# A change to a kernel

A Trainium2 kernel in raw Bass. Each change is traced through the code before it is run; then its result is given, and at the end why.

## The inputs

The reference program's inputs, by name, type and shape:

~~~text
x: float32 [128, 64, 128]
adj: float32 [128, 64, 64]
L0_gnn_W1: float32 [128, 64]
L0_gnn_b1: float32 [128]
L0_gnn_W2: float32 [128, 128]
L0_gnn_b2: float32 [128]
L0_gnn_Wa: float32 [128, 128]
L0_gnn_Wd1: float32 [128, 128]
L0_gnn_bd1: float32 [128]
L0_gnn_Wd2: float32 [128, 128]
L0_gnn_bd2: float32 [128]
L1_gnn_W: float32 [128, 128]
L1_gnn_b_lin: float32 [128]
L1_gnn_att_w1: float32 [128, 256]
L1_gnn_att_b1: float32 [128]
L1_gnn_att_w2: float32 [1, 128]
L1_gnn_att_b2: float32 [1]
L1_gnn_mlp_w1: float32 [128, 256]
L1_gnn_mlp_b1: float32 [128]
L1_gnn_mlp_w2: float32 [128, 128]
L1_gnn_mlp_b2: float32 [128]
L2_gnn_W: float32 [128, 128]
L2_gnn_b: float32 [128]
L3_gnn_W_msg: float32 [256, 128]
L3_gnn_W_upd: float32 [256, 128]
~~~

## The kernel

This version passes the check below. Parts that the changes do not touch are left out, as marked.

~~~python
from contextlib import ExitStack
import concourse.bass as bass
import numpy as np
from concourse import mybir
F32 = mybir.dt.float32
I32 = mybir.dt.int32
ALU = mybir.AluOpType
ACT = mybir.ActivationFunctionType
AX = mybir.AxisListType.X
P = 128
GRAPHS, NODES = 128, 64
NG = 64
CUTOFF = 5.0
TILES = GRAPHS // 2
PAIRS = NODES * NODES
BANK = 512
GT = 8
GROUPS = TILES // GT
GB = GT * P // BANK
CHAINS = 8 // (2 * GB)
LN2 = float(np.log(2.0))
OFFSETS = np.linspace(0.0, CUTOFF, NG, dtype=np.float32)
COEFF = float(np.float32(-0.5) / ((OFFSETS[1] - OFFSETS[0]) * (OFFSETS[1] - OFFSETS[0])))
EXP_CAP = 2.0 ** 60
MIN_NORM = 1e-15
MAX_NORM = 1.0 - 0.004
ONE_LESS = 1.0 - 1e-7
SMALL_SQ = 1.0 / 64
LN_EPS = 1e-5
class Chain:
    def __init__(self, nc, sem, name):
        self.nc, self.sem, self.done = nc, sem(name), 0
        self.signals = {kind: sem(name + "_" + kind) for kind in ("load", "late", "store", "side")}
        self.signalled = {kind: 0 for kind in self.signals}
        self.first = []
        self.steps, self.per_turn = None, None
    def put(self, engine, emit, kind=None, at=0, first=None):
        at += self.done
        for s, count in [(self.sem, at)] * bool(at) + [(self.signals[k], n) for k, n in first]:
            engine.wait_ge(s, count)
        if kind is None:
            emit().then_inc(self.sem, 1)
        else:
            emit(self.signals[kind])
    def step(self, engine, emit):
        first, self.first = self.first, []
        if self.steps is None:
            self.put(engine, emit, first=first)
            self.done += 1
        else:
            self.steps.append((engine, emit, None, self.count, first))
            self.count += 1
    def beside(self, kind, engine, emit, signals):
        if self.steps is None:
            self.put(engine, emit, kind, first=self.first)
        else:
            self.steps.append((engine, emit, kind, self.count, self.first))
        self.signalled[kind] += signals
    def side(self, engine, emit, after=False):
        kept = self.first
        if after:
            self.through("side")
        self.beside("side", engine, lambda s: emit().then_inc(s, 1), 1)
        self.first = kept
    def transfer(self, kind, pairs):
        self.beside(kind, self.nc.sync, lambda s: [self.nc.sync.dma_start(dst, src).then_inc(s, 16)
                                                   for dst, src in pairs], 16 * len(pairs))
    def through(self, kind):
        self.first = self.first + [(kind, self.signalled[kind])]
    def write(self, body, turn, n):
        before = dict(self.signalled)
        self.steps, self.count = [], 0
        body(turn, n)
        steps, self.steps = self.steps, None
        self.per_turn = {kind: self.signalled[kind] - before[kind] for kind in before}
        self.signalled = before
        return steps
def loop_together(turns, chains, body):
    for turn in range(turns):
        lists = [c.write(body, turn, n) for n, c in enumerate(chains)]
        for steps in zip(*lists):
            for c, (engine, emit, kind, at, first) in zip(chains, steps):
                c.put(engine, emit, kind, at, first)
        for c in chains:
            c.done += c.count
            for kind in c.signalled:
                c.signalled[kind] += c.per_turn[kind]
def build(nc, t, out):
    V, A, PE, GP, SP = nc.vector, nc.scalar, nc.tensor, nc.gpsimd, nc.sync
    ctx = ExitStack()
    with ctx:
        def sem(name):
            return ctx.enter_context(nc.semaphore(name))
        def sb(name, shape, dt=F32, where=ctx):
            return where.enter_context(nc.sbuf_tensor(name, shape, dt))
        def dram(name, shape):
            return nc.dram_tensor(name, shape, F32, kind="Internal").ap()
        PS = ctx.enter_context(nc.psum_tensor("PS", [P, 8, BANK], F32))
        def tiles(ap):
            return ap.rearrange("(t p) d -> p t d", p=P)
        x_in = tiles(t["x"].rearrange("b n d -> (b n) d"))
        x_out = tiles(out.rearrange("b n d -> (b n) d"))
        adj_pairs = t["adj"].rearrange("b i j -> b (i j)")
        adj_rows = tiles(t["adj"].rearrange("b i j -> (b i) j"))
        adjT_rows = tiles(t["adjT"].rearrange("b j i -> (b j) i"))
        adj_sq = dram("adj_sq", [GRAPHS, PAIRS])
        x1_d = dram("x1_d", [GRAPHS * NODES, P])
        h_d = dram("h_d", [GRAPHS * NODES, P])
        hw_d = dram("hw_d", [GRAPHS * NODES, P])
        hs_d = dram("hs_d", [GRAPHS * NODES, P])
        att_d = dram("att_d", [GRAPHS * NODES, NODES])
        chains = [Chain(nc, sem, f"chain_{n}") for n in range(CHAINS)]
        cur = [chains[0], 0]
        def v(emit): cur[0].step(V, emit)
        def a(emit): cur[0].step(A, emit)
        def pe(emit): cur[0].step(PE, emit)
        def gp(emit): cur[0].step(GP, emit)
        def together(body):
            def one(turn, n):
                cur[0], cur[1] = chains[n], n
                body(turn * CHAINS + n, n)
            loop_together(GROUPS // CHAINS, chains, one)
            cur[0], cur[1] = chains[0], 0
            for c in chains:
                c.through("side")
                if c.signalled["store"]:
                    c.through("store")
                c.step(SP, lambda: SP.nop())
        def load(pairs):
            cur[0].transfer("load", pairs)
            cur[0].through("load")
        def store(pairs): cur[0].transfer("store", pairs)
        def stored(): cur[0].through("store")
        def beside(): cur[0].through("side")
        def const(name, shape):
            return sb(name, shape)
        W = {n: const("w_" + n, [P, P]) for n in
             ("WaT", "W2T", "Wd1T", "Wd2T", "WT", "Wm1LT", "Wm1RT", "Wm2T", "Wg", "Wmsg_s", "Wmsg_r", "Wub", "WsT", "WrT")}
# ... lines 139 to 141 left out
        w2sel = const("w2sel", [P, 64])
        cols = {n: const("c_" + n, [P, 1]) for n in
                ("b1", "b2", "b2l", "bd1", "bd1l", "att_b1", "mlp_b1", "att_w2", "att_b2", "off", "hb2")}
        rows = {n: const("r_" + n, [P, P]) for n in ("bd2", "hb", "mlp_b2", "L2_b")}
        ident = const("ident", [P, P])
        ones = const("ones", [P, NODES])
        big = sb("big", [P, TILES * P + NODES])
# ... lines 149 to 156 left out
        gp(lambda: GP.affine_select(out=ident[:], in_=ident[:], compare_op=ALU.not_equal, fill=1.0,
                                    base=0, pattern=[[-1, P]], channel_multiplier=1))
        gp(lambda: GP.memset(ones[:], 1.0))
        gp(lambda: GP.memset(big[:, TILES * P:], 0.0))
        gp(lambda: GP.memset(w2sel[:], 0.0))
        gp(lambda: GP.iota(off_i[0:NG, :], [[0, 1]], base=0, channel_multiplier=1))
        gp(lambda: GP.iota(off_i[NG:P, :], [[0, 1]], base=0, channel_multiplier=1))
        def column(ap):
            return ap.rearrange("(p o) -> p o", o=1)
        def across(ap):
            return ap.rearrange("(o n) -> o n", o=1).broadcast_to([P, ap.shape[0]])
        load([
            (W["WaT"][:], t["WaT"]), (W["W2T"][:], t["W2T"]), (W["Wd1T"][:], t["Wd1T"]),
# ... lines 170 to 175 left out
            (W1two[0:NG, :], t["W1T"]), (W1two[NG:P, :], t["W1T"]),
            (cols["b1"][:], column(t["L0_gnn_b1"])), (cols["b2"][:], column(t["L0_gnn_b2"])),
            (cols["bd1"][:], column(t["L0_gnn_bd1"])), (cols["att_b1"][:], column(t["L1_gnn_att_b1"])),
            (cols["mlp_b1"][:], column(t["L1_gnn_mlp_b1"])),
            (cols["att_w2"][:], t["L1_gnn_att_w2"].rearrange("o p -> p o")),
            (cols["att_b2"][:], across(t["L1_gnn_att_b2"])),
            (rows["bd2"][:], across(t["L0_gnn_bd2"])), (rows["hb"][:], across(t["L1_gnn_b_lin"])),
            (rows["mlp_b2"][:], across(t["L1_gnn_mlp_b2"])), (rows["L2_b"][:], across(t["L2_gnn_b"])),
        ])
        early = ExitStack()
        ad = sb("ad", [P, PAIRS], where=early)
        chains[0].transfer("late", [(ad[:], adj_pairs)])
        v(lambda: V.tensor_copy(w2sel[:, 32:33], cols["att_w2"][:]))
        v(lambda: V.tensor_copy(cols["off"][:], off_i[:]))
        v(lambda: V.tensor_scalar(cols["off"][:], cols["off"][:], -CUTOFF, 1.0 / (NG - 1), ALU.mult, ALU.mult))
        v(lambda: V.tensor_scalar(cols["bd1l"][:], cols["bd1"][:], -LN2, None, ALU.add))
        v(lambda: V.tensor_scalar(cols["att_b2"][:], cols["att_b2"][:], 0.5, None, ALU.mult))
        pe(lambda: PE.transpose(PS[:, 0, 0:P], W["Wmsg_s"][:], ident[:]))
        pe(lambda: PE.transpose(PS[:, 1, 0:P], W["Wmsg_r"][:], ident[:]))
        v(lambda: V.tensor_copy(W["WsT"][:], PS[:, 0, 0:P]))
        v(lambda: V.tensor_copy(W["WrT"][:], PS[:, 1, 0:P]))
        v(lambda: V.memset(tmpc[:], -LN2))
        pe(lambda: PE.matmul(PS[:, 2, 0:8], W["W2T"][:], tmpc[:], start=True, stop=True))
        v(lambda: V.tensor_tensor(cols["b2l"][:], cols["b2"][:], PS[:, 2, 0:1], ALU.add))
        pe(lambda: PE.matmul(PS[:, 0, 0:P], W["WsT"][:], W["Wub"][:], start=True, stop=True))
        pe(lambda: PE.matmul(PS[:, 1, 0:P], W["WrT"][:], W["Wub"][:], start=True, stop=True))
        v(lambda: V.tensor_copy(W3[:, 0:P], PS[:, 0, 0:P]))
        v(lambda: V.tensor_copy(W3[:, 2 * P:3 * P], PS[:, 1, 0:P]))
        def ts(o, i, s1, op0, s2=None, op1=None):
            if op1 is None:
                v(lambda: V.tensor_scalar(o, i, s1, None, op0))
            else:
                v(lambda: V.tensor_scalar(o, i, s1, s2, op0, op1))
        def tt(o, x, y, op):
            v(lambda: V.tensor_tensor(o, x, y, op))
        def stt(o, x, s, y, op0, op1):
            v(lambda: V.scalar_tensor_tensor(o, x, s, y, op0, op1))
        def recip(o, i):
            v(lambda: V.reciprocal(o, i))
        def act(o, i, f, scale=1.0, bias=0.0):
            a(lambda: A.activation(o, i, f, bias=bias, scale=scale))
        def rsum(o, i):
            v(lambda: V.tensor_reduce(o, i, AX, ALU.add))
        def series(o, q):
            ts(o, q, 1.0 / 11, ALU.mult)
            for d in (9, 7, 5, 3):
                stt(o, o, 1.0 / d, q, ALU.add, ALU.mult)
            ts(o, o, 1.0, ALU.add)
        def artanh_over(o, q, z, ratio, m, w):
            act(w, ratio, ACT.Ln)
            ts(m, z, 0.1, ALU.max)
            recip(m, m)
            stt(w, w, 0.5, m, ALU.mult, ALU.mult)
            series(o, q)
            tt(w, w, o, ALU.subtract)
            ts(m, q, SMALL_SQ, ALU.is_ge)
            tt(w, w, m, ALU.mult)
            tt(o, o, w, ALU.add)
        def artanh(o, z, q, ratio, m, w):
            ts(m, z, -1.0, ALU.mult, 1.0, ALU.add)
            recip(m, m)
            stt(ratio, z, 1.0, m, ALU.add, ALU.mult)
            tt(q, z, z, ALU.mult)
            artanh_over(o, q, z, ratio, m, w)
            tt(o, o, z, ALU.mult)
# ... lines 241 to 256 left out
        def bc(col):
            return col.unsqueeze(2).broadcast_to([P, GT, P])
        def brow(row):
            return row[:].unsqueeze(1).broadcast_to([P, GT, P])
        def flat(buf):
            return buf[:].rearrange("p t d -> p (t d)")
        def S(n):
            return smalls[cur[1]][:, n, :]
        def place(n, width=P):
            first = (2 * cur[1] + n) * GB
            return PS[:, first:first + GB * width // P, :].rearrange("p b (t d) -> p (b t) d", d=width)
        def columns(n):
            return place(n).rearrange("p t d -> p (t d)")
        def norm_relu(X, XC, SQ, H, extra=None, read_beside=False):
            rsum(S(0), X[:])
            ts(S(0), S(0), 1.0 / P, ALU.mult)
# ... lines 273 to 281 left out
            stt(H[:], XC[:], 0.0, bc(S(1)), ALU.max, ALU.mult)
        def turn_tiles(SRC, n, DST, beside=False):
            to = place(n)
            def go():
                for k in range(GT):
                    last = PE.transpose(to[:, k, :], SRC[:, k, :], ident[:])
                return last
# ... lines 289 to 294 left out
            act(flat(DST), columns(n), ACT.Copy)
        def wide(at, parts, beside=False):
            to = columns(at)
            def go():
                for c in range(GB):
                    for n, (w, cols_of) in enumerate(parts):
                        last = PE.matmul(to[:, c * BANK:(c + 1) * BANK], w, cols_of(c),
                                         start=n == 0, stop=n == len(parts) - 1)
                return last
            if beside:
                cur[0].side(PE, go, after=True)
            else:
                pe(go)
        def half(buf):
            return lambda c: flat(buf)[:, c * BANK:(c + 1) * BANK]
        def per_tile(n, lhs, rhs, width=P):
            region = place(n, width)
            def go():
                for k in range(GT):
                    last = PE.matmul(region[:, k, :], lhs(k), rhs(k), start=True, stop=True)
                return last
            pe(go)
            return region
        def ssp(o, i, bias, bias_l):
            act(o, i, ACT.Exp, bias=bias)
            ts(o, o, EXP_CAP, ALU.min)
            act(o, o, ACT.Ln, scale=0.5, bias=half_col[:])
            stt(o, i, bias_l, o, ALU.add, ALU.max)
        v(lambda: V.memset(half_col[:], 0.5))
        def squares(o, X, SQ):
            act(SQ[:], X[:], ACT.Square)
            rsum(o, SQ[:])
        def side(o, x, y, op):
            cur[0].side(GP, lambda: GP.tensor_tensor(o, x, y, op))
        def buffers(names, tag, where, width=P):
            return [[sb(f"{n}{tag}{c}", [P, GT, width], where=where) for n in names] for c in range(CHAINS)]
        with ExitStack() as c1:
            bufs = buffers(("X", "XC", "SQ", "H", "HT"), "1", c1)
            def prepare(g, n):
                X, XC, SQ, H, HT = bufs[n]
                load([(X[:], x_in[:, bass.ds(g * GT, GT), :])])
                norm_relu(X, XC, SQ, H, read_beside=True)
                turn_tiles(H, 0, HT, beside=True)
                wide(1, [(W["WaT"][:], half(HT))], beside=True)
                rf, sums = rfT[:, bass.ds(g * (GT * P), GT * P)], columns(1)
                cur[0].side(A, lambda: A.activation(rf, sums, ACT.Copy), after=True)
            for c in chains:
                c.side(SP, lambda: SP.nop())
            for c in chains[1:]:
                c.step(SP, lambda: SP.nop())
            together(prepare)
        early.close()
        nc.all_engine_barrier()
        yT = sb("yT", [P, TILES * P])
        with ExitStack() as c2:
            filter_stage(nc, c2, PS, adj_pairs, adj_sq, rfT, yT, W1two, W["W2T"], cols)
        nc.all_engine_barrier()
        U = big[:, 0:TILES * NODES].rearrange("p (t j) -> p t j", j=NODES)
        VT = big[:, TILES * NODES:2 * TILES * NODES].rearrange("p (t j) -> p t j", j=NODES)
        VP = sb("VP", [P, TILES, NODES])
        with ExitStack() as c3:
            bufs = buffers(("X", "XC", "SQ", "H", "HT", "MX"), "3", c3)
            pair_bufs = buffers(("y2", "a1", "den", "n1", "q", "z", "m", "w", "T", "oy"), "q", c3, NODES)
            def between(g, n):
                X, XC, SQ, H, HT, MX = bufs[n]
                y2, a1, den, n1, q, z, m, w, T, oy = (x[:] for x in pair_bufs[n])
                nodes = bass.ds(g * GT, GT)
                stored()
                cur[0].transfer("late", [(X[:], x_in[:, nodes, :])])
                to = columns(0)
                pe(lambda: [PE.matmul(to[:, c * BANK:(c + 1) * BANK], W["Wd1T"][:],
                                      yT[:, bass.ds(g * (GT * P) + c * BANK, BANK)],
                                      start=True, stop=True) for c in range(GB)][-1])
                ssp(flat(HT), columns(0), cols["bd1"][:], cols["bd1l"][:])
                cur[0].through("late")
                side(X[:], X[:], brow(rows["bd2"]), ALU.add)
                y3 = per_tile(1, lambda k: HT[:, k, :], lambda k: W["Wd2T"][:])
                beside()
                tt(X[:], y3, X[:], ALU.add)
                store([(tiles(x1_d)[:, nodes, :], X[:])])
                norm_relu(X, XC, SQ, H)
                side(SQ[:], H[:], H[:], ALU.mult)
                turn_tiles(H, 0, HT)
# ... lines 378 to 380 left out
                rsum(S(2), SQ[:])
                side(XC[:], MX[:], brow(rows["hb"]), ALU.mult)
                squares(S(3), MX, SQ)
                act(S(5), S(2), ACT.Sqrt)
# ... lines 385 to 418 left out
                tt(H[:], H[:], bc(S(19)), ALU.mult)
                turn_tiles(H, 0, HT, beside=True)
                squares(S(20), H, SQ)
                x2, x2_1 = S(20), S(21)
                v(lambda: V.tensor_copy(x2_all[:, nodes], x2))
                ts(x2_1, x2, -1.0, ALU.mult, 1.0, ALU.add)
                ts(S(22), x2, -2.0, ALU.mult, 1.0, ALU.add)
# ... lines 426 to 433 left out
                series(S(25), S(24))
                tt(S(25), S(25), S(23), ALU.mult)
                tt(S(25), S(25), x2_1, ALU.mult)
                cs = S(25)
                v(lambda: V.tensor_copy(cs_all[:, nodes], cs))
                beside()
                r = per_tile(0, lambda k: HT[:, k, :], lambda k: WrlT[:], 2 * P)
                act(XC[:], r[:, :, 0:P], ACT.Copy)
                tt(SQ[:], r[:, :, P:2 * P], bc(cs), ALU.mult)
                store([(tiles(h_d)[:, nodes, :], H[:]), (tiles(hw_d)[:, nodes, :], XC[:]),
                       (tiles(hs_d)[:, nodes, :], SQ[:])])
                act(MX[:], HT[:], ACT.Square)
                first = 2 * GB * cur[1]
                def dots():
                    for k in range(GT):
                        for b in range(2):
                            ri = slice(b * NODES, (b + 1) * NODES)
                            cj = slice(k * NODES, (k + 1) * NODES)
                            PE.matmul(PS[ri, first, cj], HT[:, k, ri], HT[:, k, ri], start=True, stop=True)
                            last = PE.matmul(PS[ri, first + 1, cj], ones[:], MX[:, k, ri], start=True, stop=True)
                    return last
                pe(dots)
                G = PS[:, first, 0:GT * NODES].rearrange("p (t j) -> p t j", j=NODES)
                Y2 = PS[:, first + 1, 0:GT * NODES].rearrange("p (t j) -> p t j", j=NODES)
                def of_i(col):
                    return col.unsqueeze(2).broadcast_to([P, GT, NODES])
                act(y2, Y2, ACT.Copy)
                side(den, y2, of_i(x2), ALU.mult)
# ... lines 462 to 482 left out
                tt(T, T, a1, ALU.mult)
                beside()
                tt(VT[:, nodes, :], oy, T, ALU.mult)
                tt(m, T, of_i(x2_1), ALU.mult)
                tt(VP[:, nodes, :], m, of_i(x2_1), ALU.mult)
                stt(U[:, nodes, :], m, -1.0, n1, ALU.mult, ALU.mult)
            together(between)
        nc.all_engine_barrier()
        with ExitStack() as c4:
            attend_stage(nc, c4, PS, hw_d, hs_d, att_d, big, w2sel, cols)
        nc.all_engine_barrier()
        with ExitStack() as c5:
            bufs = buffers(("X", "XC", "SQ", "H", "ST", "UU", "AV", "AB", "ABT"), "5", c5)
            pair_bufs = buffers(("at", "am"), "p", c5, NODES)
            for c in range(CHAINS):
                for buf in bufs[c][-3:]:
                    v(lambda buf=buf: V.memset(buf[:], 0.0))
            nc.all_engine_barrier()
            def two_blocks(buf):
                return [(slice(0, NODES), buf[0:NODES, :, 0:NODES]), (slice(NODES, P), buf[NODES:P, :, NODES:P])]
            def finish(g, n):
                X, XC, SQ, H, ST, UU, AV, AB, ABT = bufs[n]
                at, am = pair_bufs[n]
                nodes = bass.ds(g * GT, GT)
                cur[0].transfer("load", [(at[:], tiles(att_d)[:, nodes, :]), (am[:], adj_rows[:, nodes, :]),
                                         (H[:], tiles(h_d)[:, nodes, :])])
                stored()
                cur[0].transfer("late", [(X[:], tiles(x1_d)[:, nodes, :])]
                                + [(blk, adj_rows[r, nodes, :]) for r, blk in two_blocks(AB)]
                                + [(blk, adjT_rows[r, nodes, :]) for r, blk in two_blocks(ABT)])
                cur[0].through("load")
                ts(at[:], at[:], 0.5, ALU.mult, 0.5, ALU.add)
                side(UU[:], H[:], bc(cs_all[:, nodes]), ALU.mult)
                turn_tiles(UU, 1, SQ, beside=True)
                tt(am[:], am[:], at[:], ALU.mult)
                tt(at[:], am[:], U[:, nodes, :], ALU.mult)
# ... lines 519 to 621 left out
CHUNK = 1024
QUARTERS = PAIRS // CHUNK
N_CHUNKS = TILES * 2 * QUARTERS
HALF = PAIRS // 2
H_BUFS, GATE_BUFS, PR_BUFS = 6, 3, 2
POSTS_BEHIND = 4
POSTS_AFTER = (1, 2, 3, 2)
SQUARES_AFTER = (0, 1)
GAUSS_AFTER = 2
G_BUFS = 3
def filter_stage(nc, own, PS, adj_pairs, adj_sq, rfT, yT, W1two, W2T, cols):
    V, A, PE, GP, SP = nc.vector, nc.scalar, nc.tensor, nc.gpsimd, nc.sync
    def sem(name):
        return own.enter_context(nc.semaphore(name))
    def sb(name, shape):
        return own.enter_context(nc.sbuf_tensor(name, shape, F32))
    G = [sb(f"f_gauss{n}", [P, PAIRS]) for n in range(G_BUFS)]
    A2 = [[sb(f"f_sq{h}{b}", [P, HALF]) for b in range(2)] for h in range(2)]
    H = [sb(f"f_h{n}", [P, CHUNK]) for n in range(H_BUFS)]
    GATE = [sb(f"f_gate{n}", [P, CHUNK]) for n in range(GATE_BUFS)]
    PR = [sb(f"f_prod{n}", [P, CHUNK]) for n in range(PR_BUFS)]
# ... lines 643 to 646 left out
    def place(c):
        return c // 8, (c % 8) // 2, c % 2
    def pre(b):
        return PS[:, 2 * b:2 * b + 2, :].rearrange("p b n -> p (b n)")
    def post(c):
        return PS[:, 4 + 2 * (c % 2):6 + 2 * (c % 2), :].rearrange("p b n -> p (b n)")
    def sp_program():
        def load_adj(tile):
            if tile >= G_BUFS:
                SP.wait_ge(s_pre, (tile - G_BUFS + 1) * 8)
            for b in range(2):
                SP.dma_start(G[tile % G_BUFS][b * NG:(b + 1) * NG, :],
                             adj_pairs[2 * tile + b:2 * tile + b + 1, :].broadcast_to([NG, PAIRS])
                             ).then_inc(s_adj[tile % G_BUFS], 16)
        def load_squares(tile, h, b):
            if tile >= 1:
                SP.wait_ge(s_gate, (tile - 1) * 8 + 4 * h + 2 + b + 1)
            row = adj_sq[2 * tile + b:2 * tile + b + 1, h * HALF:(h + 1) * HALF]
            SP.dma_start(A2[h][b][:], row.broadcast_to([P, HALF])).then_inc(s_sq[h][b], 16)
        load_adj(0)
        load_adj(1)
        for tile in range(TILES):
            for h in range(2):
                for b in range(2):
                    load_squares(tile, h, b)
                if h == 0 and tile + 2 < TILES:
                    load_adj(tile + 2)
    def act_program():
        def half_of(tile, h):
            return G[tile % G_BUFS][:, h * HALF:(h + 1) * HALF]
        def squares(tile, h):
            if h == 0:
                A.wait_ge(s_adj[tile % G_BUFS], (tile // G_BUFS + 1) * 32)
            A.activation(half_of(tile, h), half_of(tile, h), ACT.Square, bias=cols["off"][:]).then_inc(s_diff, 1)
        def gauss(tile):
            for h in range(2):
                A.wait_ge(s_diff, 2 * tile + h + 1)
                A.activation(half_of(tile, h), half_of(tile, h), ACT.Exp, scale=COEFF).then_inc(s_gauss, 1)
        for h in range(2):
            squares(0, h)
        gauss(0)
        for c in range(N_CHUNKS):
            tile, q, b = place(c)
            A.wait_ge(s_pre, c + 1)
            if c >= H_BUFS:
                A.wait_ge(s_post, c - H_BUFS + 1)
            A.activation(H[c % H_BUFS][:], pre(b), ACT.Softplus, bias=cols["b1"][:]).then_inc(s_ssp, 1)
            if b == 1 and tile + 1 < TILES:
                if q in SQUARES_AFTER:
                    squares(tile + 1, SQUARES_AFTER.index(q))
                if q == GAUSS_AFTER:
                    gauss(tile + 1)
    def pe_program():
        def filters(tile, q):
            PE.wait_ge(s_gauss, 2 * tile + q // 2 + 1)
            if tile or q:
                PE.wait_ge(s_ssp, tile * 8 + 2 * q)
            for n in range(2):
                for b in range(2):
                    r = slice(b * NG, (b + 1) * NG)
                    last = PE.matmul(PS[:, 2 * b + n, :], W1two[r, :],
                                     G[tile % G_BUFS][r, q * CHUNK + n * BANK:q * CHUNK + (n + 1) * BANK],
                                     start=True, stop=True)
                    if n == 1:
                        last.then_inc(s_pre, 1)
        def messages(c):
            PE.wait_ge(s_ssp, c + 1)
            if c >= 2:
                PE.wait_ge(s_prod, c - 1)
            for n in range(2):
                last = PE.matmul(PS[:, 4 + 2 * (c % 2) + n, :], W2T[:], H[c % H_BUFS][:, n * BANK:(n + 1) * BANK],
                                 start=True, stop=True)
            last.then_inc(s_post, 1)
        c = -POSTS_BEHIND
        for tile in range(TILES):
            for q in range(QUARTERS):
                filters(tile, q)
                for _ in range(POSTS_AFTER[q]):
                    if c >= 0:
                        messages(c)
                    c += 1
        while c < N_CHUNKS:
            messages(c)
            c += 1
    def by_pair(ap):
        return ap.rearrange("p (i j) -> p i j", j=NODES)
    def gp_program():
        for c in range(N_CHUNKS):
            tile, q, b = place(c)
            h = q // 2
            GP.wait_ge(s_sq[h][b], (tile + 1) * 16)
            if c >= GATE_BUFS:
                GP.wait_ge(s_prod, c - GATE_BUFS + 1)
            node = tile * P + b * NODES
            rf = rfT[:, node:node + NODES].unsqueeze(1).broadcast_to([P, CHUNK // NODES, NODES])
            squares = A2[h][b][:, (q % 2) * CHUNK:(q % 2 + 1) * CHUNK]
            GP.tensor_tensor(by_pair(GATE[c % GATE_BUFS][:]), rf, by_pair(squares), ALU.mult).then_inc(s_gate, 1)
    def dve_program():
        def total(c):
            tile, q, b = place(c)
            first = tile * P + b * NODES + q * (CHUNK // NODES)
            V.wait_ge(s_prod, c + 1)
            V.tensor_reduce(yT[:, first:first + CHUNK // NODES], by_pair(PR[c % PR_BUFS][:]), AX,
                            ALU.add).then_inc(s_sum, 1)
        for c in range(N_CHUNKS):
            V.wait_ge(s_post, c + 1)
            V.wait_ge(s_gate, c + 1)
            if c >= PR_BUFS:
                V.wait_ge(s_sum, c - PR_BUFS + 1)
            V.scalar_tensor_tensor(PR[c % PR_BUFS][:], post(c), cols["b2l"][:], GATE[c % GATE_BUFS][:],
                                   ALU.add, ALU.mult).then_inc(s_prod, 1)
            if c:
                total(c - 1)
        total(N_CHUNKS - 1)
    sp_program()
    act_program()
    pe_program()
    gp_program()
    dve_program()
DT = 8
DOT_GROUPS = TILES // DT
def attend_stage(nc, own, PS, hw_d, hs_d, att_d, uv, w2sel, cols):
    V, A, PE, GP, SP = nc.vector, nc.scalar, nc.tensor, nc.gpsimd, nc.sync
    def sem(name):
        return own.enter_context(nc.semaphore(name))
    def sb(name, shape):
        return own.enter_context(nc.sbuf_tensor(name, shape, F32))
    Q = [sb(f"a_q{b}", [P, PAIRS]) for b in range(2)]
    QV, QU = sb("a_qv", [P, PAIRS]), sb("a_qu", [P, PAIRS])
    ST = [sb(f"a_w{b}", [P, P]) for b in range(2)]
    SI = [sb(f"a_silu{n}", [P, CHUNK]) for n in range(2)]
    ATT = sb("a_att", [P, BANK])
    VS, US = sb("a_vs", [P, NODES]), sb("a_us", [P, NODES])
    Z = 7
    att_out = att_d.rearrange("(g m q i) j -> g q m (i j)", g=DOT_GROUPS, q=4, i=BANK // NODES)
    s_w = [sem(f"s_w{b}") for b in range(2)]
    s_ones, s_v, s_u, s_q = sem("s_ones"), sem("s_v"), sem("s_u"), sem("s_q")
    s_vs, s_us = sem("s_vs"), sem("s_us")
    s_first, s_silu, s_dot = sem("s_first"), sem("s_silu"), sem("s_dot")
    s_tanh, s_out = sem("s_tanh"), sem("s_out")
    def rows_of(b):
        return slice(b * NODES, (b + 1) * NODES)
    def before(engine, s, count):
        if count > 0:
            engine.wait_ge(s, count)
    def by_pair(ap):
        return ap.rearrange("p (i j) -> p i j", j=NODES)
    square = [NODES, NODES, NODES]
    def sp_program():
        for tile in range(TILES):
            for b in range(2):
                before(SP, s_first, (tile - 1) * 8 + 4 * b + 4)
                row = slice(tile * P + b * NODES, tile * P + (b + 1) * NODES)
                SP.dma_start(ST[b][rows_of(b), :], hw_d[row, :]).then_inc(s_w[b], 16)
                SP.dma_start(ST[b][rows_of(1 - b), :], hs_d[row, :]).then_inc(s_w[b], 16)
    def gp_program():
        for b in range(2):
            GP.memset(Q[b][rows_of(1 - b), :], 1.0).then_inc(s_ones, 1)
        GP.wait_ge(s_ones, 2)
        for b in range(2):
            o = by_pair(Q[b][rows_of(1 - b), :])
            GP.affine_select(out=o, in_=o, compare_op=ALU.is_equal, fill=0.0, base=0,
                             pattern=[[-1, NODES], [0, NODES]], channel_multiplier=1).then_inc(s_ones, 1)
        for tile in range(TILES):
            for b in range(2):
                r = rows_of(b)
                before(GP, s_q, (tile - 1) * 2 + b + 1)
                GP.wait_ge(s_vs, tile * 2 + b + 1)
                GP.affine_select(out=by_pair(QV[r, :]), in_=VS[r, :].unsqueeze(2).broadcast_to(square),
                                 compare_op=ALU.is_equal, fill=0.0, base=0,
                                 pattern=[[0, NODES], [-1, NODES]], channel_multiplier=1).then_inc(s_v, 1)
                GP.wait_ge(s_us, tile * 2 + b + 1)
                GP.affine_select(out=by_pair(QU[r, :]), in_=US[r, :].unsqueeze(1).broadcast_to(square),
                                 compare_op=ALU.is_equal, fill=0.0, base=0,
                                 pattern=[[-1, NODES], [0, NODES]], channel_multiplier=1).then_inc(s_u, 1)
    def dve_program():
        def copy_uv(tile, b):
            r = rows_of(b)
            v, u = (TILES + tile) * NODES, tile * NODES
            V.tensor_copy(VS[r, :], uv[r, v:v + NODES]).then_inc(s_vs, 1)
            V.tensor_copy(US[r, :], uv[r, u:u + NODES]).then_inc(s_us, 1)
        for b in range(2):
            copy_uv(0, b)
        for tile in range(TILES):
            for b in range(2):
                r = rows_of(b)
                V.wait_ge(s_v, tile * 2 + b + 1)
                V.wait_ge(s_u, tile * 2 + b + 1)
                if tile + 1 < TILES:
                    copy_uv(tile + 1, b)
                before(V, s_first, (tile - 1) * 8 + 4 * b + 4)
                V.tensor_tensor(Q[b][r, :], QV[r, :], QU[r, :], ALU.add).then_inc(s_q, 1)
    def pe_program():
        def first(n):
            tile, b, c = n // 8, (n // 4) % 2, n % 4
            if c == 0:
                PE.wait_ge(s_q, tile * 2 + b + 1)
                PE.wait_ge(s_w[b], (tile + 1) * 32)
            before(PE, s_silu, n - 1)
            for m in range(2):
                last = PE.matmul(PS[:, 2 * (n % 2) + m, :], ST[b][:],
                                 Q[b][:, c * CHUNK + m * BANK:c * CHUNK + (m + 1) * BANK], start=True, stop=True)
            last.then_inc(s_first, 1)
        def dot(n):
            tile, b, c = n // 8, (n // 4) % 2, n % 4
            group, tl = tile // DT, tile % DT
            head = tl == 0 and b == 0 and c < 2
            if head and c == 0:
                before(PE, s_tanh, group)
            PE.wait_ge(s_silu, n + 1)
            for m in range(2):
                q, lane = (2 * c + m) % 4, 4 * tl + 2 * b + (2 * c + m) // 4
                last = PE.matmul(PS[32 * q:32 * q + 32, Z, :], w2sel[:, 32 - lane:64 - lane],
                                 SI[n % 2][:, m * BANK:(m + 1) * BANK], start=head, stop=True,
                                 skip_group_check=True)
            last.then_inc(s_dot, 1)
        PE.wait_ge(s_ones, 4)
        n_all = TILES * 8
        for n in range(n_all):
            first(n)
            if n:
                dot(n - 1)
        dot(n_all - 1)
    def act_program():
        for n in range(TILES * 8):
            A.wait_ge(s_first, n + 1)
            before(A, s_dot, n - 1)
            pre = PS[:, 2 * (n % 2):2 * (n % 2) + 2, :].rearrange("p b n -> p (b n)")
            A.activation(SI[n % 2][:], pre, ACT.Silu, bias=cols["att_b1"][:]).then_inc(s_silu, 1)
            if n % (8 * DT) == 8 * DT - 1:
                g = n // (8 * DT)
                A.wait_ge(s_dot, n + 1)
                before(A, s_out, g * 64)
                A.activation(ATT[:], PS[:, Z, :], ACT.Tanh, scale=0.5, bias=cols["att_b2"][:]).then_inc(s_tanh, 1)
                A.wait_ge(s_tanh, g + 1)
                for q in range(4):
                    A.dma_start(att_out[g:g + 1, q, :, :].rearrange("o m n -> (o m) n"),
                                ATT[32 * q:32 * q + 32, :]).then_inc(s_out, 16)
    sp_program()
    gp_program()
    dve_program()
    pe_program()
    act_program()
    SP.wait_ge(s_out, DOT_GROUPS * 64)
def kernel(**inputs):
    import numpy as _np
    import concourse.bacc as _bacc
    from concourse import mybir as _mybir
    from concourse.bass_utils import run_bass_kernel_spmd as _run
    turned = {"adj": "adjT", "L0_gnn_W1": "W1T", "L0_gnn_W2": "W2T", "L0_gnn_Wa": "WaT", "L0_gnn_Wd1": "Wd1T",
              "L0_gnn_Wd2": "Wd2T", "L1_gnn_W": "WT", "L1_gnn_att_w1": "WattT", "L1_gnn_mlp_w1": "Wm1T",
              "L1_gnn_mlp_w2": "Wm2T"}
    straight = ["x", "adj", "L0_gnn_b1", "L0_gnn_b2", "L0_gnn_bd1", "L0_gnn_bd2", "L1_gnn_b_lin",
                "L1_gnn_att_b1", "L1_gnn_att_w2", "L1_gnn_att_b2", "L1_gnn_mlp_b1", "L1_gnn_mlp_b2",
                "L2_gnn_W", "L2_gnn_b", "L3_gnn_W_msg", "L3_gnn_W_upd"]
    arrays = {n: _np.ascontiguousarray(inputs[n]) for n in straight}
    for n, name in turned.items():
        arrays[name] = _np.ascontiguousarray(_np.swapaxes(_np.asarray(inputs[n]), -1, -2))
    nc = _bacc.Bacc("TRN2", target_bir_lowering=False, num_devices=1)
    t = {n: nc.dram_tensor("in_" + n, a.shape, _mybir.dt.from_np(a.dtype), kind="ExternalInput").ap()
         for n, a in arrays.items()}
    out = nc.dram_tensor("out_x", arrays["x"].shape, _mybir.dt.float32, kind="ExternalOutput").ap()
    build(nc, t, out)
    r = _run(nc, [{"in_" + n: a for n, a in arrays.items()}], core_ids=[0])
    return r.results[0]["out_x"]
~~~

## The check

Each version is built for the chip and then run in the instruction-level simulator with its race detector on. The run must end, and the outputs must be finite and agree with the reference within bounds. A version can fail by a data race, a semaphore race, a deadlock, NaN or inf, wrong values, a read of memory that it has not written, or a refusal by the build. The simulator fills memory that was never written with NaN and refuses most reads of bytes that still belong to an earlier tile.

## Change 1, to the kernel above

~~~diff
--- before.py
+++ after.py
@@ -14,6 +14,8 @@
 TILES = GRAPHS // 2
 PAIRS = NODES * NODES
 BANK = 512
+BLOCK = 16
+BLOCKS = NODES // BLOCK
 GT = 8
 GROUPS = TILES // GT
 GB = GT * P // BANK
@@ -107,7 +109,7 @@
         x1_d = dram("x1_d", [GRAPHS * NODES, P])
         h_d = dram("h_d", [GRAPHS * NODES, P])
         hw_d = dram("hw_d", [GRAPHS * NODES, P])
-        hs_d = dram("hs_d", [GRAPHS * NODES, P])
+        own_d = dram("own_d", [GRAPHS, BLOCKS, 2, BLOCK, P])
         att_d = dram("att_d", [GRAPHS * NODES, NODES])
         chains = [Chain(nc, sem, f"chain_{n}") for n in range(CHAINS)]
         cur = [chains[0], 0]
@@ -182,6 +184,9 @@
             (rows["bd2"][:], across(t["L0_gnn_bd2"])), (rows["hb"][:], across(t["L1_gnn_b_lin"])),
             (rows["mlp_b2"][:], across(t["L1_gnn_mlp_b2"])), (rows["L2_b"][:], across(t["L2_gnn_b"])),
         ])
+        jmask, imask = const("jmask", [P, P // 4]), const("imask", [P, BLOCK])
+        v(lambda: V.tensor_reduce(jmask[:], ident[:].rearrange("p (b j) -> p j b", b=4), AX, ALU.add))
+        v(lambda: V.tensor_reduce(imask[:], ident[:].rearrange("p (b i) -> p i b", i=BLOCK), AX, ALU.add))
         early = ExitStack()
         ad = sb("ad", [P, PAIRS], where=early)
         chains[0].transfer("late", [(ad[:], adj_pairs)])
@@ -355,6 +360,8 @@
         with ExitStack() as c3:
             bufs = buffers(("X", "XC", "SQ", "H", "HT", "MX"), "3", c3)
             pair_bufs = buffers(("y2", "a1", "den", "n1", "q", "z", "m", "w", "T", "oy"), "q", c3, NODES)
+            def own_rows(u, b, i):
+                return own_d.rearrange("(t b) i u n d -> b i u n t d", b=2)[b, i, u]
             def between(g, n):
                 X, XC, SQ, H, HT, MX = bufs[n]
                 y2, a1, den, n1, q, z, m, w, T, oy = (x[:] for x in pair_bufs[n])
@@ -440,8 +447,9 @@
                 r = per_tile(0, lambda k: HT[:, k, :], lambda k: WrlT[:], 2 * P)
                 act(XC[:], r[:, :, 0:P], ACT.Copy)
                 tt(SQ[:], r[:, :, P:2 * P], bc(cs), ALU.mult)
-                store([(tiles(h_d)[:, nodes, :], H[:]), (tiles(hw_d)[:, nodes, :], XC[:]),
-                       (tiles(hs_d)[:, nodes, :], SQ[:])])
+                store([(tiles(h_d)[:, nodes, :], H[:]), (tiles(hw_d)[:, nodes, :], XC[:])]
+                      + [(own_rows(u, b, i)[:, nodes, :], buf[b * NODES + i * BLOCK:b * NODES + (i + 1) * BLOCK])
+                         for u, buf in enumerate((XC, SQ)) for b in range(2) for i in range(BLOCKS)])
                 act(MX[:], HT[:], ACT.Square)
                 first = 2 * GB * cur[1]
                 def dots():
@@ -489,7 +497,7 @@
             together(between)
         nc.all_engine_barrier()
         with ExitStack() as c4:
-            attend_stage(nc, c4, PS, hw_d, hs_d, att_d, big, w2sel, cols)
+            attend_stage(nc, c4, PS, hw_d, own_d, att_d, U, VT, jmask, imask, w2sel, cols)
         nc.all_engine_barrier()
         with ExitStack() as c5:
             bufs = buffers(("X", "XC", "SQ", "H", "ST", "UU", "AV", "AB", "ABT"), "5", c5)
@@ -765,129 +773,146 @@
     dve_program()
 DT = 8
 DOT_GROUPS = TILES // DT
-def attend_stage(nc, own, PS, hw_d, hs_d, att_d, uv, w2sel, cols):
+SETS = TILES * 4
+TILE_PAIRS = 2 * PAIRS // 4
+SLOTS, SI_BUFS = 3, 4
+def attend_stage(nc, own, PS, hw_d, own_d, att_d, U, VT, jmask, imask, w2sel, cols):
     V, A, PE, GP, SP = nc.vector, nc.scalar, nc.tensor, nc.gpsimd, nc.sync
     def sem(name):
         return own.enter_context(nc.semaphore(name))
     def sb(name, shape):
         return own.enter_context(nc.sbuf_tensor(name, shape, F32))
-    Q = [sb(f"a_q{b}", [P, PAIRS]) for b in range(2)]
-    QV, QU = sb("a_qv", [P, PAIRS]), sb("a_qu", [P, PAIRS])
-    ST = [sb(f"a_w{b}", [P, P]) for b in range(2)]
-    SI = [sb(f"a_silu{n}", [P, CHUNK]) for n in range(2)]
-    ATT = sb("a_att", [P, BANK])
-    VS, US = sb("a_vs", [P, NODES]), sb("a_us", [P, NODES])
+    HW = [sb(f"a_hw{n}", [P, P]) for n in range(2)]
+    OWN = [sb(f"a_own{n}", [P, BLOCKS, P]) for n in range(2)]
+    USRC = sb("a_u", [P, TILES, BLOCKS, NODES // 2])
+    VD = [sb(f"a_vd{n}", [P, TILE_PAIRS]) for n in range(2)]
+    UD = [sb(f"a_ud{n}", [P, TILE_PAIRS]) for n in range(2)]
+    SI = [sb(f"a_silu{n}", [P, CHUNK]) for n in range(SI_BUFS)]
+    ATT = [sb(f"a_att{n}", [P, BANK]) for n in range(2)]
     Z = 7
-    att_out = att_d.rearrange("(g m q i) j -> g q m (i j)", g=DOT_GROUPS, q=4, i=BANK // NODES)
-    s_w = [sem(f"s_w{b}") for b in range(2)]
-    s_ones, s_v, s_u, s_q = sem("s_ones"), sem("s_v"), sem("s_u"), sem("s_q")
-    s_vs, s_us = sem("s_vs"), sem("s_us")
-    s_first, s_silu, s_dot = sem("s_first"), sem("s_silu"), sem("s_dot")
-    s_tanh, s_out = sem("s_tanh"), sem("s_out")
-    def rows_of(b):
-        return slice(b * NODES, (b + 1) * NODES)
+    att_out = att_d.rearrange("(t b i n) (j m) -> b i j t n m", b=2, i=BLOCKS, n=BLOCK, j=2)
+    s_rows, s_ones, s_u = [sem(f"s_rows{n}") for n in range(2)], sem("s_ones"), [sem(f"s_u{n}") for n in range(2)]
+    s_vd, s_ud, s_pair, s_silu, s_dot = sem("s_vd"), sem("s_ud"), sem("s_pair"), sem("s_silu"), sem("s_dot")
+    s_tanh, s_out = sem("s_tanh"), [sem(f"s_out{n}") for n in range(2)]
     def before(engine, s, count):
         if count > 0:
             engine.wait_ge(s, count)
-    def by_pair(ap):
-        return ap.rearrange("p (i j) -> p i j", j=NODES)
-    square = [NODES, NODES, NODES]
+    def rows_of(c):
+        return slice(32 * c, 32 * c + 32)
     def sp_program():
+        def load_u(g):
+            SP.wait_ge(s_ones, g + 1)
+            for c in range(4):
+                b, j = c // 2, c % 2
+                for i in range(BLOCKS):
+                    SP.dma_start(USRC[32 * c:32 * c + BLOCK, g * DT:(g + 1) * DT, i, :],
+                                 U[b * NODES + i * BLOCK:b * NODES + (i + 1) * BLOCK, g * DT:(g + 1) * DT,
+                                   j * 32:j * 32 + 32]).then_inc(s_u[g % 2], 16)
+        def load_rows(tile):
+            before(SP, s_pair, (tile - 1) * 8)
+            n = tile % 2
+            SP.dma_start(HW[n][:], hw_d[tile * P:(tile + 1) * P, :]).then_inc(s_rows[n], 16)
+            for c in range(4):
+                SP.dma_start(OWN[n][rows_of(c), :, :],
+                             own_d[2 * tile + c // 2].rearrange("i u n d -> (u n) i d")).then_inc(s_rows[n], 16)
+        def store_att(g):
+            SP.wait_ge(s_tanh, g + 1)
+            for c in range(4):
+                b, j = c // 2, c % 2
+                for i in range(BLOCKS):
+                    rows = 32 * c + DT * i
+                    SP.dma_start(att_out[b, i, j, g * DT:(g + 1) * DT],
+                                 ATT[g % 2][rows:rows + DT, :].rearrange("p (n m) -> p n m", m=NODES // 2)
+                                 ).then_inc(s_out[g % 2], 16)
+        load_rows(0)
+        load_u(0)
+        load_rows(1)
         for tile in range(TILES):
-            for b in range(2):
-                before(SP, s_first, (tile - 1) * 8 + 4 * b + 4)
-                row = slice(tile * P + b * NODES, tile * P + (b + 1) * NODES)
-                SP.dma_start(ST[b][rows_of(b), :], hw_d[row, :]).then_inc(s_w[b], 16)
-                SP.dma_start(ST[b][rows_of(1 - b), :], hs_d[row, :]).then_inc(s_w[b], 16)
+            if tile % DT == 0 and tile + DT < TILES:
+                load_u(tile // DT + 1)
+            if tile >= 2:
+                load_rows(tile)
+            if tile % DT == 2 and tile > DT:
+                store_att(tile // DT - 1)
+        store_att(DOT_GROUPS - 1)
     def gp_program():
-        for b in range(2):
-            GP.memset(Q[b][rows_of(1 - b), :], 1.0).then_inc(s_ones, 1)
-        GP.wait_ge(s_ones, 2)
-        for b in range(2):
-            o = by_pair(Q[b][rows_of(1 - b), :])
-            GP.affine_select(out=o, in_=o, compare_op=ALU.is_equal, fill=0.0, base=0,
-                             pattern=[[-1, NODES], [0, NODES]], channel_multiplier=1).then_inc(s_ones, 1)
+        for g in range(DOT_GROUPS):
+            GP.memset(USRC[:, g * DT:(g + 1) * DT, :], 1.0).then_inc(s_ones, 1)
         for tile in range(TILES):
-            for b in range(2):
-                r = rows_of(b)
-                before(GP, s_q, (tile - 1) * 2 + b + 1)
-                GP.wait_ge(s_vs, tile * 2 + b + 1)
-                GP.affine_select(out=by_pair(QV[r, :]), in_=VS[r, :].unsqueeze(2).broadcast_to(square),
-                                 compare_op=ALU.is_equal, fill=0.0, base=0,
-                                 pattern=[[0, NODES], [-1, NODES]], channel_multiplier=1).then_inc(s_v, 1)
-                GP.wait_ge(s_us, tile * 2 + b + 1)
-                GP.affine_select(out=by_pair(QU[r, :]), in_=US[r, :].unsqueeze(1).broadcast_to(square),
-                                 compare_op=ALU.is_equal, fill=0.0, base=0,
-                                 pattern=[[-1, NODES], [0, NODES]], channel_multiplier=1).then_inc(s_u, 1)
+            n = tile % 2
+            if tile % DT == 0:
+                GP.wait_ge(s_u[tile // DT % 2], (tile // DT // 2 + 1) * 16 * 16)
+            before(GP, s_pair, (tile - 1) * 8)
+            u = USRC[:, tile, :, :].unsqueeze(2).broadcast_to([P, 4, BLOCK, 32])
+            own_i = imask[:].unsqueeze(1).unsqueeze(3).broadcast_to([P, 4, BLOCK, 32])
+            GP.tensor_tensor(UD[n][:].rearrange("p (b i m) -> p b i m", b=4, i=BLOCK), u, own_i, ALU.mult
+                             ).then_inc(s_ud, 1)
     def dve_program():
-        def copy_uv(tile, b):
-            r = rows_of(b)
-            v, u = (TILES + tile) * NODES, tile * NODES
-            V.tensor_copy(VS[r, :], uv[r, v:v + NODES]).then_inc(s_vs, 1)
-            V.tensor_copy(US[r, :], uv[r, u:u + NODES]).then_inc(s_us, 1)
-        for b in range(2):
-            copy_uv(0, b)
         for tile in range(TILES):
-            for b in range(2):
-                r = rows_of(b)
-                V.wait_ge(s_v, tile * 2 + b + 1)
-                V.wait_ge(s_u, tile * 2 + b + 1)
-                if tile + 1 < TILES:
-                    copy_uv(tile + 1, b)
-                before(V, s_first, (tile - 1) * 8 + 4 * b + 4)
-                V.tensor_tensor(Q[b][r, :], QV[r, :], QU[r, :], ALU.add).then_inc(s_q, 1)
+            n = tile % 2
+            before(V, s_pair, (tile - 1) * 8)
+            shape = [P, NODES, 32]
+            V.tensor_tensor(VD[n][:].rearrange("p (i m) -> p i m", m=32),
+                            VT[:, tile, :].unsqueeze(2).broadcast_to(shape),
+                            jmask[:].unsqueeze(1).broadcast_to(shape), ALU.mult).then_inc(s_vd, 1)
     def pe_program():
-        def first(n):
-            tile, b, c = n // 8, (n // 4) % 2, n % 4
-            if c == 0:
-                PE.wait_ge(s_q, tile * 2 + b + 1)
-                PE.wait_ge(s_w[b], (tile + 1) * 32)
-            before(PE, s_silu, n - 1)
-            for m in range(2):
-                last = PE.matmul(PS[:, 2 * (n % 2) + m, :], ST[b][:],
-                                 Q[b][:, c * CHUNK + m * BANK:c * CHUNK + (m + 1) * BANK], start=True, stop=True)
-            last.then_inc(s_first, 1)
-        def dot(n):
-            tile, b, c = n // 8, (n // 4) % 2, n % 4
-            group, tl = tile // DT, tile % DT
-            head = tl == 0 and b == 0 and c < 2
-            if head and c == 0:
+        def bank(s, c):
+            return PS[:, 2 * ((2 * s + c // 2) % SLOTS) + c % 2, :]
+        def inputs(s):
+            n = s // 4 % 2
+            if s % 4 == 0:
+                tile = s // 4
+                PE.wait_ge(s_rows[n], (tile // 2 + 1) * 5 * 16)
+                PE.wait_ge(s_vd, tile + 1)
+                PE.wait_ge(s_ud, tile + 1)
+            part = slice(s % BLOCKS * BANK, (s % BLOCKS + 1) * BANK)
+            for c in range(4):
+                r = rows_of(c)
+                if c % 2 == 0:
+                    before(PE, s_silu, 2 * s + c // 2 - SLOTS + 1)
+                PE.matmul(bank(s, c), HW[n][r, :], VD[n][r, part], start=True, stop=False)
+            for c in range(4):
+                r = rows_of(c)
+                last = PE.matmul(bank(s, c), OWN[n][r, s % BLOCKS, :], UD[n][r, part], start=False, stop=True)
+                if c % 2:
+                    last.then_inc(s_pair, 1)
+        def dots(s):
+            group, lane = s // (4 * DT), s % 4 * DT + s // 4 % DT
+            head = s % (4 * DT) == 0
+            if head:
                 before(PE, s_tanh, group)
-            PE.wait_ge(s_silu, n + 1)
-            for m in range(2):
-                q, lane = (2 * c + m) % 4, 4 * tl + 2 * b + (2 * c + m) // 4
-                last = PE.matmul(PS[32 * q:32 * q + 32, Z, :], w2sel[:, 32 - lane:64 - lane],
-                                 SI[n % 2][:, m * BANK:(m + 1) * BANK], start=head, stop=True,
-                                 skip_group_check=True)
+            PE.wait_ge(s_silu, 2 * s + 2)
+            for c in range(4):
+                last = PE.matmul(PS[32 * c:32 * c + 32, Z, :], w2sel[:, 32 - lane:64 - lane],
+                                 SI[(2 * s + c // 2) % SI_BUFS][:, c % 2 * BANK:(c % 2 + 1) * BANK],
+                                 start=head, stop=True, skip_group_check=True)
             last.then_inc(s_dot, 1)
-        PE.wait_ge(s_ones, 4)
-        n_all = TILES * 8
-        for n in range(n_all):
-            first(n)
-            if n:
-                dot(n - 1)
-        dot(n_all - 1)
+        for s in range(SETS):
+            inputs(s)
+            if s:
+                dots(s - 1)
+        dots(SETS - 1)
     def act_program():
-        for n in range(TILES * 8):
-            A.wait_ge(s_first, n + 1)
-            before(A, s_dot, n - 1)
-            pre = PS[:, 2 * (n % 2):2 * (n % 2) + 2, :].rearrange("p b n -> p (b n)")
-            A.activation(SI[n % 2][:], pre, ACT.Silu, bias=cols["att_b1"][:]).then_inc(s_silu, 1)
-            if n % (8 * DT) == 8 * DT - 1:
-                g = n // (8 * DT)
-                A.wait_ge(s_dot, n + 1)
-                before(A, s_out, g * 64)
-                A.activation(ATT[:], PS[:, Z, :], ACT.Tanh, scale=0.5, bias=cols["att_b2"][:]).then_inc(s_tanh, 1)
-                A.wait_ge(s_tanh, g + 1)
-                for q in range(4):
-                    A.dma_start(att_out[g:g + 1, q, :, :].rearrange("o m n -> (o m) n"),
-                                ATT[32 * q:32 * q + 32, :]).then_inc(s_out, 16)
+        def attention(g):
+            A.wait_ge(s_dot, (g + 1) * 4 * DT)
+            before(A, s_out[g % 2], g // 2 * 16 * 16)
+            A.activation(ATT[g % 2][:], PS[:, Z, :], ACT.Tanh, scale=0.5, bias=cols["att_b2"][:]).then_inc(s_tanh, 1)
+        for p in range(2 * SETS):
+            slot = 2 * (p % SLOTS)
+            A.wait_ge(s_pair, p + 1)
+            before(A, s_dot, (p - SI_BUFS) // 2 + 1)
+            A.activation(SI[p % SI_BUFS][:], PS[:, slot:slot + 2, :].rearrange("p b n -> p (b n)"), ACT.Silu,
+                         bias=cols["att_b1"][:]).then_inc(s_silu, 1)
+            if p % (8 * DT) == 1 and p > 1:
+                attention(p // (8 * DT) - 1)
+        attention(DOT_GROUPS - 1)
     sp_program()
     gp_program()
     dve_program()
     pe_program()
     act_program()
-    SP.wait_ge(s_out, DOT_GROUPS * 64)
+    for n in range(2):
+        SP.wait_ge(s_out[n], DOT_GROUPS // 2 * 16 * 16)
 def kernel(**inputs):
     import numpy as _np
     import concourse.bacc as _bacc
~~~

### Trace

**1. The diff in order.**
- Constants: `BLOCK=16`, `BLOCKS=4`. DRAM `hs_d` is replaced by `own_d [128,4,2,16,128]`.
- Setup: `jmask [P,32]` and `imask [P,16]`, two reductions of `ident` placed after the constant load.
- `between`: `own_rows`, and the store grows from 3 to 18 DMAs.
- Call: `U`, `VT` and the masks replace `big`.
- `attend_stage`: new buffers HW, OWN, USRC, VD, UD (HW, OWN, VD and UD doubled), four SI and two ATT. Three PSUM slots in banks 0-5, `Z=7`. New semaphores s_rows[2], s_u[2], s_vd, s_ud, s_pair, s_out[2]. All five programs are rewritten.

**2. Masks.** `load` leaves the "load" wait in `first`. The new `v` step takes it and clears it. Do the later `cols` copies lose it? Each later step waits for the chain count, which includes the step that waited for the load, so the order holds. `ident` comes from earlier chain steps. `"p (b j) -> p j b"` gives [P,32,4] reduced to [P,32], so jmask is p%32==m. imask is [P,16,8] reduced, p%16==i. Both are allocated in `ctx` before `early`.

**3. The store.** `own_d.rearrange(...)[b, i, u]` is [16,64,128], and with `nodes` [16,8,128]. The source `buf[16 rows]` is [16,8,128]. b, i and u cover 2·4·2 blocks over all groups, so every byte of `own_d` is written, hw at u=0 and hs at u=1. The count is `16 * len(pairs)` = 288, taken up by `through("store")` through `signalled`. The step sits where the old store sat. `together` ends with a store wait per chain and a barrier follows, so reads of `own_d` come after. Part of `between` is left out; the printed lines keep `stored()` at the top of the turn.

**4. Meaning of the sums.** Old: hw[j]·VT[j,i] + hw[i]·U[i,j] + hs[i]. New first matmul: rows 32c.. of HW are graph c//2, nodes 32(c%2)+jj, and VD column i*32+m is VT[p,i] where jj==m. That is the first term. New second: OWN partitions are (u n), UD is USRC·imask, with U in rows 32c..32c+15 and 1.0 in rows +16..+31. That gives hw[i]·U plus hs[i]. `part` is 512 columns, 16 i by 32 m, and the last ends at 2048 = TILE_PAIRS. The values agree.

**5. Operand legality.** `UD` has three free dimensions, [4,16,32], in both inputs and the output; the skill's VectorE operand page gives `s3s3d3_tt` three 3-D patterns, which fits. Row tiles start at 0/32/64/96, the starts the Trainium skill's TensorE page lists. N is 512, one bank. SBUF DMAs step partitions only in dim 0.

**6. Two row tiles in one bank?** `bank(s,c)`: s=0 gives banks 0,1,2,3; s=1 gives 4,5,0,1; s=2 gives 2,3,4,5. Within a set the four row tiles use four banks. In s=1, row tile 2 writes bank 0, used by row tile 0 in s=0. The wait there is `s_silu >= 2+1-3+1 = 1`, so silu p=0 has finished reading, and it had waited for `s_pair >= 1`. Generally slot p waits for p-2 silus, so p-3 is done. The row-tile collision closes on that line.

**7. s_pair on c=1 and c=3.** It must cover c=0 and c=2 as well. The Trainium skill's TensorE page says matmuls start and complete in program order, so it does. ACT p reads slot p%3, the same index as 2s+c//2. The count is 2 per set, 8 per tile. `start=True, stop=False` opens one group per bank and the second matmul in the same bank closes it.

**8. Double buffers.** `before(.., s_pair, (tile-1)*8)`: tile 2 waits for 8, tile 0 done; tile 63 waits for 496, tile 61 done. It guards HW/OWN, VD and UD, each indexed tile%2. `s_rows[n]` grows by 5·16 = 80 per load; PE waits for (tile//2+1)·80. The next increment of that semaphore is issued only after s_pair shows that PE passed the earlier wait.

**9. USRC.** The memset of group g increments s_ones, and load_u(g) waits for g+1, so ones are laid before U. There are 16 DMAs, 256 per group. GP waits for 256, 256, 512, 512. Could load_u(2) satisfy the wait of group 0? It is issued at tile 8, after load_rows(7) waited for s_pair 48, which needs UD of tile 0 and so that wait. For g=3 the previous wait is s_pair 112. Closed. The GP read of its own ones follows memset, DMA and s_u, so the Q7-core hazard is covered by a semaphore.

**10. SI and dots.** ACT p waits for s_dot ≥ (p-4)//2+1: p=3 gives 0, p=4 and 5 give 1, p=6 gives 2. SI[p%4] was read by dots((p-4)//2), so this is exact. dots(s) waits for silu 2s+2. Lane = 8·block + tile%8, at most 31, so the slice `32-lane:64-lane` stays inside w2sel. At s%32==0 all four quadrants of bank 7 get `start=True`; each clears only its own quadrant.

**11. attention.** At p=65 ACT waits for s_dot 32. dots(31) follows inputs(32), which needs silu at most 63 and is met. dots(32) waits for s_tanh 1. ACT has already done p=64 and 65, so inputs(33), which needs 65, proceeds. No cycle. The last call waits for s_dot 256, all sets. Bank 7 has no PE write during the read.

**12. ATT stores.** Row 32c+8i+tl and column n*32+m match `att_out[b,i,j,t]` = [8,16,32]. store_att(0) is issued at tile 10, after s_tanh 1. attention(2) waits for s_out[0] ≥ 256; attention(7) waits for s_out[1] ≥ 768, stores 1, 3 and 5, with store 5 issued at tile 50. The final waits are 4·256 = 1024 each. Store 7 comes after the loop and waits for s_tanh 8.

**13. SP cycles.** SP at tile 8g+2 waits for s_tanh g after loading rows up to that tile. attention(g-1) falls at tile 8g, whose rows and u group are loaded. It progresses.

**14. Space.** The new stage takes 1+4+32+16+16+16+4 = 89 KiB, plus VP 16 = 105. `filter_stage` takes at least 48+32+24+12+8 = 124 KiB on the same base, with yT, before VP exists. The new masks add 192 bytes to that base; its total is not fully printed, so the residue stays a small unknown.

**15. Weighing.** No fault was found. The riskiest new access is the row tile writing a bank another row tile used one set before; `before(PE, s_silu, 2 * s + c // 2 - SLOTS + 1)` closes it. What remains is a builder rule on views or on hidden uses of `hs_d`. The forecast is a pass.

Verdict before the run: it passes the check (chance of passing: 85 in 100).

### Result

The version passed the check. It also gave the right result on a Trainium2 chip.

## Why change 1 passed

A near version failed with a semaphore race:

~~~text
SemaphoreRace: Pool (I-14999) waits for semaphore $128 s_u >= 128, which can be met by SP (I-14595) (incremented it to 16), SP (I-14596) (incremented it to 32), SP (I-14597) (incremented it to 48), SP (I-14598) (incremented it to 64), SP (I-14599) (incremented it to 80), SP (I-14600) (incremented it to 96), SP (I-14601) (incremented it to 112), SP (I-14602) (incremented it to 128) and also by SP (I-14597) (incremented it to 48), SP (I-14598) (incremented it to 64), SP (I-14599) (incremented it to 80), SP (I-14600) (incremented it to 96), SP (I-14601) (incremented it to 112), SP (I-14602) (incremented it to 128), SP (I-14606) (incremented it to 144), SP (I-14607) (incremented it to 160): on h [cut]
~~~

From that version to this one (the hunks that bear on the fault; 2 others are left out):

~~~diff
--- before.py
+++ after.py
@@ -792,5 +792,5 @@
     Z = 7
     att_out = att_d.rearrange("(t b i n) (j m) -> b i j t n m", b=2, i=BLOCKS, n=BLOCK, j=2)
-    s_rows, s_ones, s_u = [sem(f"s_rows{n}") for n in range(2)], sem("s_ones"), sem("s_u")
+    s_rows, s_ones, s_u = [sem(f"s_rows{n}") for n in range(2)], sem("s_ones"), [sem(f"s_u{n}") for n in range(2)]
     s_vd, s_ud, s_pair, s_silu, s_dot = sem("s_vd"), sem("s_ud"), sem("s_pair"), sem("s_silu"), sem("s_dot")
     s_tanh, s_out = sem("s_tanh"), [sem(f"s_out{n}") for n in range(2)]
@@ -798,26 +798,28 @@
         if count > 0:
             engine.wait_ge(s, count)
-    def block(s, c):
-        return s // 4, c // 2, c % 2, (s + c) % BLOCKS
+    def rows_of(c):
+        return slice(32 * c, 32 * c + 32)
     def sp_program():
         def load_u(g):
             SP.wait_ge(s_ones, g + 1)
-            for b in range(2):
+            for c in range(4):
+                b, j = c // 2, c % 2
                 for i in range(BLOCKS):
-                    SP.dma_start(USRC[32 * i:32 * i + BLOCK, g * DT:(g + 1) * DT, b * NODES:(b + 1) * NODES],
-                                 U[b * NODES + i * BLOCK:b * NODES + (i + 1) * BLOCK, g * DT:(g + 1) * DT, :]
-                                 ).then_inc(s_u, 16)
+                    SP.dma_start(USRC[32 * c:32 * c + BLOCK, g * DT:(g + 1) * DT, i, :],
+                                 U[b * NODES + i * BLOCK:b * NODES + (i + 1) * BLOCK, g * DT:(g + 1) * DT,
+                                   j * 32:j * 32 + 32]).then_inc(s_u[g % 2], 16)
         def load_rows(tile):
             before(SP, s_pair, (tile - 1) * 8)
             n = tile % 2
             SP.dma_start(HW[n][:], hw_d[tile * P:(tile + 1) * P, :]).then_inc(s_rows[n], 16)
-            SP.dma_start(OWN[n][:], own_d[2 * tile:2 * tile + 2].rearrange("b i u n d -> (i u n) b d")
-                         ).then_inc(s_rows[n], 16)
+            for c in range(4):
+                SP.dma_start(OWN[n][rows_of(c), :, :],
+                             own_d[2 * tile + c // 2].rearrange("i u n d -> (u n) i d")).then_inc(s_rows[n], 16)
         def store_att(g):
             SP.wait_ge(s_tanh, g + 1)
             for c in range(4):
-                for k in range(4):
-                    _, b, j, i = block(k, c)
-                    rows = 32 * c + DT * k
+                b, j = c // 2, c % 2
+                for i in range(BLOCKS):
+                    rows = 32 * c + DT * i
                     SP.dma_start(att_out[b, i, j, g * DT:(g + 1) * DT],
                                  ATT[g % 2][rows:rows + DT, :].rearrange("p (n m) -> p n m", m=NODES // 2)
@@ -840,7 +842,7 @@
             n = tile % 2
             if tile % DT == 0:
-                GP.wait_ge(s_u, (tile // DT + 1) * 8 * 16)
+                GP.wait_ge(s_u[tile // DT % 2], (tile // DT // 2 + 1) * 16 * 16)
             before(GP, s_pair, (tile - 1) * 8)
-            u = USRC[:, tile, :].rearrange("p (b m) -> p b m", b=4).unsqueeze(2).broadcast_to([P, 4, BLOCK, 32])
+            u = USRC[:, tile, :, :].unsqueeze(2).broadcast_to([P, 4, BLOCK, 32])
             own_i = imask[:].unsqueeze(1).unsqueeze(3).broadcast_to([P, 4, BLOCK, 32])
             GP.tensor_tensor(UD[n][:].rearrange("p (b i m) -> p b i m", b=4, i=BLOCK), u, own_i, ALU.mult
~~~

In the near version `load_u(0)` and `load_u(1)` both add to the single `s_u`. SP issues the second group without any wait that shows Pool has passed its first one or that the first group has landed; `s_ones` orders only the memsets. Pool's `GP.wait_ge(s_u, (tile // DT + 1) * 8 * 16)` at tile 0 asks for 128. The message gives two ways to reach it: the eight increments I-14595 to I-14602, or six of those (I-14597 to I-14602) plus I-14606 and I-14607. In the second case I-14595 and I-14596, likely two blocks of group 0, may not have landed.

The passing version uses `s_u[g % 2]`, so groups 0 and 1 count apart, and each of Pool's waits asks for all 16 DMAs of its group: 256, then 512 on the same semaphore. Group 2 returns to `s_u[0]` only at SP's tile 8, after `load_rows(7)` waited for `s_pair` 48. That count needs UD of tile 0, which Pool wrote after its wait for 256. Group 3 likewise follows `s_pair` 112, past Pool's wait at tile 8.

The rule comes from the message and from the Trainium skill's page on DMA, which says that DMAs in flight on one semaphore can fill each other's count and asks for one semaphore per in-flight slot. The near version on a chip: not run.

The trace in hindsight. The forecast was right. Step 9 decided it: waits of 256, 256, 512, 512, with group 2 held behind `s_pair` 48 and group 3 behind 112; both recount correctly. Step 15 ranked the shared PSUM bank as riskiest, while the near run broke on `s_u`, which step 9 had already closed. Step 5 fitted the Pool operands `[4,16,32]` to a VectorE layout, so it rested on a guess about Pool; the pass settles that the build takes them. Steps 3 and 14 leaned partly on left-out lines of `between` and the base allocation; the pass settles both doubts, the store order and the space.

To carry over. When a change issues DMA groups ahead of their consumer, check that no later group can add to the semaphore the consumer still waits on before the increments that this wait counts have arrived: alternate semaphores, and find the wait that holds each reuse until the earlier wait has passed or the increments it counts have arrived.
